# A change to a kernel

A Trainium2 kernel in raw Bass. Each change is traced through the code before it is run; then its result is given, and at the end why.

## The inputs

From the reference program:

~~~python
kernel_name = 'mk_adaln_ffn_d1_seqx_r4_3c47a5'
_drawn_inputs = setup_inputs
def setup_inputs(seed: int=0):
    np.random.seed(seed)
    _w = jnp.asarray
    def _rec_inputs():
        import jax
        import jax.numpy as jnp
        _rk = jax.random.key(seed)
        x = -7.109e-05 + 0.9999 * jax.random.normal(jax.random.fold_in(_rk, 1), (64, 64, 1024), jnp.float32)
        _lenS = 64 - jax.random.randint(jax.random.fold_in(_rk, 7), (64,), 0, max(1, 64 // 4) + 1, jnp.int32)
        _lenS2 = 64 - jax.random.randint(jax.random.fold_in(_rk, 8), (64,), 0, max(1, 64 // 4) + 1, jnp.int32)
        itok_B_0_15 = jax.random.randint(jax.random.fold_in(_rk, 11), (64,), 0, 16, jnp.int32)
        return (x, itok_B_0_15)
    x, itok_B_0_15 = _rec_inputs()
    def _L0_cond_setup():
        import jax, jax.numpy as jnp
        import numpy as np
        NUM_CONDITIONS = 16
        IN_CH = 64
        OUT_CH = 64
        B = 64
        T = 1024
        key = jax.random.key(seed)
        k_x, k_w, k_c = jax.random.split(key, 3)
        x = jax.random.normal(k_x, (B, IN_CH, T), dtype=jnp.float32)
        bound = float(np.sqrt(6.0 / IN_CH))
        weights = jax.random.uniform(k_w, (NUM_CONDITIONS, IN_CH, OUT_CH), dtype=jnp.float32, minval=-bound, maxval=bound)
        condition = jax.random.randint(k_c, (B,), 0, NUM_CONDITIONS, dtype=jnp.int64)
        return {'x': x, 'weights': weights, 'condition': condition}
    _L0_cond_all = _L0_cond_setup()
    _L0_cond_in = {k: v for k, v in _L0_cond_all.items() if k in ('weights',)}
    del _L0_cond_all
    def _L0_ffn_setup():
        import jax, jax.numpy as jnp
        import numpy as np
        import math
        B, S, IN, OUT = (4, 512, 1024, 1024)
        E, R, K = (8, 64, 128)
        SCALE = 64.0 / 64.0
        MULTIPLIER = 1.0
        key = jax.random.key(seed)
        ks = jax.random.split(key, 6)
        return {'x': jax.random.normal(ks[0], (B, S, IN), jnp.float32), 'W_org': jax.random.normal(ks[1], (OUT, IN), jnp.float32) * 0.02, 'lora_down': jax.random.normal(ks[2], (E, IN, R), jnp.float32) * 0.02, 'lora_up': jax.random.normal(ks[3], (E, R, OUT), jnp.float32) * 0.02, 'lora_keys': jax.random.normal(ks[4], (E, K), jnp.float32), 'Wq': jax.random.normal(ks[5], (K, IN), jnp.float32) * 0.02}
    _L0_ffn_all = _L0_ffn_setup()
    _L0_ffn_in = {k: v for k, v in _L0_ffn_all.items() if k in ('W_org', 'lora_down', 'lora_up', 'lora_keys', 'Wq')}
    del _L0_ffn_all
    return {'x': x, 'itok_B_0_15': itok_B_0_15, 'L0_cond_weights': _L0_cond_in['weights'], 'L0_ffn_W_org': _L0_ffn_in['W_org'], 'L0_ffn_lora_down': _L0_ffn_in['lora_down'], 'L0_ffn_lora_up': _L0_ffn_in['lora_up'], 'L0_ffn_lora_keys': _L0_ffn_in['lora_keys'], 'L0_ffn_Wq': _L0_ffn_in['Wq']}
def setup_inputs(seed=0):
    import zlib
    import numpy as np
    out = dict(_drawn_inputs(seed))
    spreads = {}
    factors = {'L0_ffn_lora_keys': 8.0, 'L0_ffn_Wq': 8.0}
    for name, (base, spread) in spreads.items():
        noise = np.random.default_rng([zlib.crc32(name.encode()), seed]).standard_normal(out[name].shape)
        drawn = base * np.exp(spread * noise) if base else spread * noise
        out[name] = jnp.asarray(drawn.astype(out[name].dtype))
    for name, factor in factors.items():
        out[name] = (out[name] * factor).astype(out[name].dtype)
    return out
~~~

## The kernel

This version passes the check below. Parts that the changes do not touch are left out, as marked.

~~~python
from contextlib import ExitStack
import concourse.bass as bass
from concourse import mybir
P = 128
F32 = mybir.dt.float32
F32R = mybir.dt.float32r
I32 = mybir.dt.int32
ALU = mybir.AluOpType
ACT = mybir.ActivationFunctionType
AX = mybir.AxisListType
PASSES = ((0, 0), (1, 0), (0, 1))
P1, P2, P6, P7, P5, P3, P4 = range(7)
# ... lines 13 to 24 left out
):
    B, C, IN = x.shape
    NCOND = cond_w.shape[0]
    OUT = w_org.shape[0]
    E, _, R = lora_down.shape
    K = wq.shape[0]
    ER = E * R
    BT = P // C
    T = B // BT
    NQ = T // 4
    NP = T // 2
    KC = IN // P
    EC = ER // P
    OC = OUT // P
    N = 512
    BQ = 4 * BT
    DP = 4
# ... lines 42 to 47 left out
    down_v = lora_down.rearrange("(n a) (k p) r -> n p (a k) r", n=DP, k=KC)
# ... lines 49 to 53 left out
    with ExitStack() as ctx:
# ... lines 55 to 58 left out
        def sem(name):
            return ctx.enter_context(nc.semaphore(name))
        tu = [at(f"tu_{s}", 28672 * n, [P, NS, 2, N], F32R) for n, s in enumerate("hl")]
        down = [at(f"down_{s}", 57344 + 16384 * n, [P, KC, ER], F32R) for n, s in enumerate("hl")]
        yq = [at(f"yq_{s}", 90112 + 16384 * n, [P, KC, N], F32R) for n, s in enumerate("hl")]
        y_full = at("y_full", 122880, [P, 8, 4, P])
# ... lines 65 to 69 left out
        wq_raw = at("wq_raw", 172032, [P, IN])
# ... lines 71 to 94 left out
        ident = small("ident", [P, P])
        ones_r = small("ones_r", [P, P], F32R)
        gate = small("gate", [P, E, KC])
        keys_sb = small("keys_sb", [E, K])
        keys_t = small("keys_t", [K, E])
# ... lines 100 to 113 left out
        h_ps = psum("h_ps", [P, 2, N])
        x_ps = psum("x_ps", [P, 2, N])
        w_ps = psum("w_ps", [P, 2, N])
        keys_ps = h_ps[:, 0, 0:E]
        gate_ps = h_ps[:, 1, 128:128 + KC * E].rearrange("p (k e) -> p k e", e=E)
        scores = h_ps[:, 1, 0:2 * BQ * E]
        cond_loaded = sem("cond_loaded")
        keys_loaded = sem("keys_loaded")
        x_loaded = [sem(f"x_loaded_{i}") for i in range(4)]
        cw_loaded = [sem(f"cw_loaded_{i}") for i in range(4)]
        down_loaded = [sem(f"down_loaded_{n}") for n in range(DP)]
        wq_loaded = sem("wq_loaded")
        up_loaded = [sem(f"up_loaded_{n}") for n in range(EC)]
# ... lines 127 to 135 left out
        keys_turned = sem("keys_turned")
        keys_ready = sem("keys_ready")
        gate_done = sem("gate_done")
        gate_ready = sem("gate_ready")
        down_hi = sem("down_hi")
        down_lo = [sem(f"down_lo_{n}") for n in range(DP)]
        tu_sum = sem("tu_sum")
        tu_hi = sem("tu_hi")
        tu_lo = sem("tu_lo")
        tu_lo_pool = sem("tu_lo_pool")
        y_done = sem("y_done")
# ... lines 147 to 155 stand in the diff
        z_lo = sem("z_lo")
        scores_done = sem("scores_done")
        scores_ready = sem("scores_ready")
# ... lines 159 to 164 left out
        h_done = sem("h_done")
        g_ready = sem("g_ready")
# ... lines 167 to 172 left out
        r4_ready = sem("r4_ready")
        c11_ready = sem("c11_ready")
        c12_ready = sem("c12_ready")
# ... lines 176 to 200 left out
        def raw_piece(n):
            return down_raw[n][:, :].rearrange("p (a k r) -> p a k r", a=EP, k=KC)
# ... lines 203 to 232 left out
        def _(sp):
            def load_x(t):
                i = t % 4
                if t >= 4:
                    sp.wait_ge(y_done, 2 * (t - 3))
                sp.dma_start(x_sb[:, i, :], x_v[t, :, :]).then_inc(x_loaded[i], 16)
            def load_cw(t):
                i = t % 4
                if t >= 4:
                    sp.wait_ge(cw_ready, t - 3)
# ... lines 243 to 248 stand in the diff
                t, r = n // 2, n % 2
                sp.wait_ge(*copied(n))
                sp.dma_start(y_dram[t // 2, :, 4 * r:4 * r + 4, t % 2, :],
                             y_full[:, n % 8, :, :]).then_inc(y_stored[n % 8], 16)
            def store_r(j, b, ready):
                sp.wait_ge(ready, j + 1)
                sp.dma_start(r_dram[j, :, b, :], blk[j % 2][:, b, :]).then_inc(r_stored[j % 2], 16)
            def load_org(c):
                if c < 4:
                    sp.wait_ge(y_done, 2 * (T - 3 + c))
                else:
                    sp.wait_ge(org_turned, 2 * (c - 3))
                sp.dma_start(x_sb[:, c % 4, :], org_v[c]).then_inc(org_loaded[c % 4], 16)
            def load_yb(p):
                for n in range(4 * p, 4 * p + 4):
                    sp.wait_ge(y_stored[n % 8], 16 * (n // 8 + 1))
# ... lines 265 to 271 left out
            def load_xb(p, h):
                sp.dma_start(blkx[:, h, :, :].rearrange("p n s -> p (n s)"), x_rows[p, h]).then_inc(xb_loaded[h], 16)
            def store_out(p, b, added):
                sp.wait_ge(x_added, 4 * p + added)
                h, n = b // 2, b % 2
                sp.dma_start(out_rows[p, h][:, n * N:(n + 1) * N], blk[p % 3][:, b, :]).then_inc(out_stored[p % 3], 16)
            load_x(0)
            load_x(1)
            sp.wait_ge(cond_loaded, 16)
            sp.wait_ge(first_steps, 1)
            load_cw(0)
# ... lines 283 to 303 stand in the diff
                load_cw(t)
                load_x(t)
            for q in range(NQ):
                j0, j1 = 2 * q, 2 * q + 1
# ... lines 308 to 323 left out
                if q == NQ - 1:
                    for s in (P1, P2, P4):
                        sp.wait_ge(ga_hi[s], NP - 1)
                        sp.wait_ge(ga_lo[s], NP - 1)
                    for s in range(4):
                        sp.wait_ge(s_ready[s], NP - 1)
# ... lines 330 to 346 left out
            for p in range(NP):
                store_out(p, 0, 1)
                store_out(p, 3, 2)
                if p + 2 < NP:
                    if p == 0:
                        sp.wait_ge(tb_hi, 7)
                        sp.wait_ge(tb_lo, 7)
                    else:
                        sp.wait_ge(out_stored[(p - 1) % 3], 64 * ((p - 1) // 3 + 1))
                    load_r(p + 2)
                    for n in (P1, P2, P4):
                        sp.wait_ge(ba_hi[n], p + 1)
                        sp.wait_ge(ba_lo[n], p + 1)
                    for n in range(4):
                        sp.wait_ge(bs_ready[n], p + 1)
# ... lines 362 to 367 left out
                    load_xb(p + 1, 1)
            for i in range(3):
# ... lines 370 to 381 stand in the diff
                if t >= 3:
                    pool.wait_ge(y_done, 2 * (t - 2))
                pool.tensor_copy(cws[:, t % 3, :, :, :],
                                 cw_sb[:, i, :, :].rearrange("p b (d h) -> p b h d", h=2)).then_inc(cw_ready, 1)
            def split_up(n, hi):
                pool.wait_ge(tu_hi, hi)
                pool.tensor_tensor(tu[1][:, n, :, :], TU[n], tu[0][:, n, :, :], ALU.subtract).then_inc(tu_lo_pool, 1)
            def split_down(n):
                pool.wait_ge(down_loaded[n], 16)
                pool.wait_ge(down_hi, n + 1)
                pool.tensor_tensor(down_piece(1, n), raw_piece(n), down_piece(0, n),
                                   ALU.subtract).then_inc(down_lo[n], 1)
# ... lines 394 to 400 left out
            pool.memset(ident[:, :], 0.0).then_inc(first_steps, 1)
            pool.memset(ones_r[:, :].bitcast(F32), 1.0).then_inc(first_steps, 1)
            pool.wait_ge(first_steps, 2)
            pool.affine_select(out=ident[:, :], in_=ident[:, :], compare_op=ALU.not_equal, fill=1.0,
                               base=0, pattern=[[-1, P]], channel_multiplier=1).then_inc(first_steps, 1)
# ... lines 406 to 432 stand in the diff
                add_x(p, 1, o12_ready)
# ... lines 434 to 441 stand in the diff
                for b in range(BT):
                    which = act.value_load(cond_sb[0:1, BT * t + b:BT * t + b + 1], min_val=0, max_val=NCOND - 1)
                    act.dma_start(cw_sb[b * C:(b + 1) * C, t % 4, b, :], cond_w[which, :, :]).then_inc(cw_loaded[t % 4], 16)
            def copy_y(n):
# ... lines 446 to 453 stand in the diff
                t, r = n // 2, n % 2
# ... lines 455 to 462 stand in the diff
            def split_z(q):
                act.wait_ge(z_ready, q + 1)
                copy(zs[:, 0, :], z[:, :], z_hi)
            def exps(q):
                act.wait_ge(sdiff_ready, q + 1)
                nc.scalar.activation(sexp[:, :, :], sdiff[:, :, :], ACT.Exp,
                                     scale=1.0 / (C * float(K) ** 0.5)).then_inc(sexp_ready, 1)
            def hi_block(j, n, h, c):
                act.wait_ge(g_ready, EC * (j // 2) + 2 * c + 2)
                if j == 0 and n == P1:
                    act.wait_ge(down_lo[2], 1)
                    act.wait_ge(down_lo[3], 1)
# ... lines 475 to 477 left out
            def hi_sum(j, n, s):
                act.wait_ge(s_ready[s], j + 1)
                if j >= 1:
                    act.wait_ge(up_done[n], j)
                copy(g_slot(0, n), g_sum(s), ga_hi[n])
            def take_r(j, b, after, ready):
                act.wait_ge(up_done[after], j + 1)
                if j < 2:
                    act.wait_ge(tu_hi, 6 + j)
                    act.wait_ge(tu_lo, 4 + j)
                else:
                    act.wait_ge(r_stored[j % 2], 64 * (j // 2))
                copy(blk[j % 2][:, b, :], x_ps[:, j % 2, :], ready)
            def split_up(n, value):
                act.wait_ge(tu_sum, value)
                copy(tu[0][:, n, :, :], TU[n], tu_hi)
            def split_org(n):
                copy(tb[0][n][:, :, :], TBF[n], tb_hi)
# ... lines 496 to 503 stand in the diff
                if c < 4:
                    copy(org_f[0][0][:, :, c * P:(c + 1) * P], y_ps[:, 0, :].rearrange("p (k n) -> p k n", k=4), org_a)
                else:
                    act.wait_ge(org_turned, 2 * c + 2)
                    copy(org_f[1][1][:, :, (c - 4) * P:(c - 3) * P],
# ... lines 509 to 514 left out
            def b_hi_sum(p, n, s):
# ... lines 516 to 518 left out
                copy(b_slot(0, n), b_sum(s), ba_hi[n])
            act.dma_start(cond_sb[:, :], cond_v).then_inc(cond_loaded, 16)
            act.dma_start(keys_sb[:, :], lora_keys).then_inc(keys_loaded, 16)
            act.wait_ge(cond_loaded, 16)
# ... lines 523 to 554 stand in the diff
                else:
                    take_org(0)
                if q == 0:
                    for m in range(EC):
# ... lines 559 to 564 stand in the diff
                else:
                    take_org(1)
                hi_block(j0, P1, 0, 0)
                hi_sum(j0, P7, 2)
                if q == 0:
                    split_up(P3, 0)
                if more:
                    copy_y(n + 4)
                    copy_y(n + 5)
                else:
                    take_org(2)
# ... lines 576 to 584 stand in the diff
                hi_block(j0, P2, 0, 1)
                if more:
                    copy_y(n + 7)
# ... lines 588 to 638 stand in the diff
                take_r(j1, 3, P5, r4_ready)
                if more:
                    split_y(n + 7)
                else:
                    act.wait_ge(up_done[P7], NP)
                    b_hi_block(0, P1, 0, 0)
                take_r(j1, 1, P3, c12_ready)
            act.wait_ge(up_done[P4], NP)
# ... lines 647 to 670 left out
        def _(dve):
            def sub(dst, a, b, done):
                nc.vector.tensor_tensor(dst, a, b, ALU.subtract).then_inc(done, 1)
            def add(dst, a, b, done):
                nc.vector.tensor_tensor(dst, a, b, ALU.add).then_inc(done, 1)
            def copy_y(n):
                dve.wait_ge(y_done, n + 1)
                nc.vector.tensor_copy(y_full[:, n % 8, :, :],
                                      y_bank(n).rearrange("p (k n) -> p k n", k=4)).then_inc(y_copied_dve, 1)
# ... lines 680 to 693 stand in the diff
                sub(down_piece(1, n), raw_piece(n), down_piece(0, n), down_lo[n])
            def gate_sums(q):
                dve.wait_ge(y_summed, 8 * q + 8)
                nc.vector.tensor_tensor(yg[:, :, :, :],
                                        ysum[:, :, :].rearrange("p k b -> p b k").unsqueeze(2).to_broadcast([P, BQ, E, KC]),
                                        gate[:, :, :].unsqueeze(1).to_broadcast([P, BQ, E, KC]),
                                        ALU.mult).then_inc(yg_ready, 1)
                dve.wait_ge(yg_ready, q + 1)
                if q >= 1:
                    dve.wait_ge(z_hi, q)
                nc.vector.tensor_reduce(z[:, :].rearrange("p (b e) -> p b e", b=BQ), yg[:, :, :, :], AX.X,
                                        ALU.add).then_inc(z_ready, 1)
            def split_z(q):
                dve.wait_ge(z_ready, q + 1)
                dve.wait_ge(z_hi, q + 1)
                sub(zs[:, 1, :], z[:, :], zs[:, 0, :], z_lo)
            def softmax_first(q):
                dve.wait_ge(scores_done, q + 1)
                nc.vector.tensor_reduce(ssb[:, :, :].rearrange("p b e -> p (b e)"),
                                        scores.rearrange("p (h n) -> p n h", h=2), AX.X,
                                        ALU.add).then_inc(scores_ready, 1)
                dve.wait_ge(scores_ready, q + 1)
                nc.vector.tensor_reduce(smax[:, :], ssb[:, :, :], AX.X, ALU.max).then_inc(smax_ready, 1)
                dve.wait_ge(smax_ready, q + 1)
                nc.vector.tensor_tensor(sdiff[:, :, :], ssb[:, :, :],
                                        smax[:, :].unsqueeze(2).to_broadcast([P, BQ, E]),
                                        ALU.subtract).then_inc(sdiff_ready, 1)
            def softmax_last(q):
                dve.wait_ge(sexp_ready, q + 1)
                nc.vector.tensor_reduce(ssum[:, :], sexp[:, :, :], AX.X, ALU.add).then_inc(ssum_ready, 1)
                dve.wait_ge(ssum_ready, q + 1)
                nc.vector.reciprocal(srec[:, :], ssum[:, :]).then_inc(srec_ready, 1)
                dve.wait_ge(srec_ready, q + 1)
                for e in range(2):
                    rows64 = slice(e * R, (e + 1) * R)
                    nc.vector.tensor_tensor(coef[rows64, :, :],
                                            sexp[rows64, :, :].rearrange("p b (m e) -> p m b e", e=2)[:, :, :, e],
                                            srec[rows64, :].unsqueeze(1).to_broadcast([R, EC, BQ]),
                                            ALU.mult).then_inc(coef_ready, 1)
            def scale_h(q, m):
                dve.wait_ge(coef_ready, 2 * q + 2)
                dve.wait_ge(h_done, EC * q + m + 1)
                if q == 0 and m == 0:
                    dve.wait_ge(down_lo[0], 1)
                    dve.wait_ge(down_lo[1], 1)
                if q >= 1:
# ... lines 740 to 746 stand in the diff
            def sum_1(j):
                dve.wait_ge(g_ready, EC * (j // 2) + 4)
                if j >= 1:
                    dve.wait_ge(ga_hi[P5], j)
                    dve.wait_ge(ga_lo[P5], j)
# ... lines 752 to 759 left out
            def sum_3(j):
                dve.wait_ge(g_ready, EC * (j // 2) + 2)
                if j >= 1:
                    dve.wait_ge(ga_hi[P7], j)
                    dve.wait_ge(ga_lo[P7], j)
                sub(g_sum(2), g_block(j, 0, 0), g_block(j, 1, 0), s_ready[2])
            def sum_4(j):
                dve.wait_ge(s_ready[1], j + 1)
                if j >= 1:
                    dve.wait_ge(ga_hi[P3], j)
                    dve.wait_ge(ga_lo[P3], j)
                sub(g_sum(3), g_block(j, 0, 1), g_sum(1), s_ready[3])
            def lo_block(j, n, h, c):
                dve.wait_ge(ga_hi[n], j + 1)
                dve.wait_ge(g_ready, EC * (j // 2) + 2 * c + 2)
                sub(g_slot(1, n), g_block(j, h, c), g_slot(0, n), ga_lo[n])
            def lo_sum(j, n, s):
                dve.wait_ge(ga_hi[n], j + 1)
                dve.wait_ge(s_ready[s], j + 1)
                sub(g_slot(1, n), g_sum(s), g_slot(0, n), ga_lo[n])
            def end_c11(j):
                dve.wait_ge(up_done[P2], j + 1)
                dve.wait_ge(r1_ready, j + 1)
                add(blk[j % 2][:, 0, :], w_ps[:, 0, :], blk[j % 2][:, 0, :], c11_ready)
            def end_c22(j):
                dve.wait_ge(up_done[P7], j + 1)
                dve.wait_ge(r4_ready, j + 1)
                add(blk[j % 2][:, 3, :], w_ps[:, 1, :], blk[j % 2][:, 3, :], c22_ready)
            def end_c21(j):
                dve.wait_ge(up_done[P4], j + 1)
                dve.wait_ge(r2_ready, j + 1)
                add(blk[j % 2][:, 2, :], w_ps[:, 1, :], blk[j % 2][:, 2, :], c21_ready)
            def split_up(n, value):
                dve.wait_ge(tu_hi, value)
                sub(tu[1][:, n, :, :], TU[n], tu[0][:, n, :, :], tu_lo)
            def split_org(n, value):
                dve.wait_ge(tb_hi, value)
                sub(tb[1][n][:, :, :], TBF[n], tb[0][n][:, :, :], tb_lo)
# ... lines 798 to 804 stand in the diff
                                      y_ps[:, 1, :].rearrange("p (k n) -> p k n", k=4)).then_inc(org_b, 1)
            def sum_org(c):
                cols = slice((c - 4) * P, (c - 3) * P)
                dve.wait_ge(org_turned, 2 * c + 1)
                dve.wait_ge(tb_lo, 1)
                b12 = y_ps[:, 0, :].rearrange("p (k n) -> p k n", k=4)
                sub(org_f[0][0][:, :, cols], b12, org_f[0][0][:, :, cols], t1_part)
                dve.wait_ge(org_c, c - 3)
                sub(org_f[0][1][:, :, cols], org_f[1][1][:, :, cols], b12, t3_part)
            def b_sum_1(p):
                dve.wait_ge(yb_loaded[p % 2], 32 * (p // 2 + 1))
                if p >= 1:
                    dve.wait_ge(ba_hi[P5], p)
                    dve.wait_ge(ba_lo[P5], p)
# ... lines 819 to 833 left out
            def b_sum_4(p):
                dve.wait_ge(bs_ready[1], p + 1)
                if p >= 1:
                    dve.wait_ge(ba_hi[P3], p)
                    dve.wait_ge(ba_lo[P3], p)
# ... lines 839 to 855 left out
            def end_o22(p):
                dve.wait_ge(base_done[P7], p + 1)
                dve.wait_ge(b4_ready, p + 1)
                add(blk[p % 3][:, 3, :], w_ps[:, 1, :], blk[p % 3][:, 3, :], o22_ready)
            def end_o21(p):
# ... lines 861 to 916 stand in the diff
                else:
                    take_org(2)
                if q == 0:
# ... lines 920 to 925 stand in the diff
                sum_1(j0)
                sum_2(j0)
                lo_block(j0, P2, 0, 1)
# ... lines 929 to 938 stand in the diff
                    sub(U21, U21, U22, tu_sum)
# ... lines 940 to 984 stand in the diff
            end_c21(NP - 1)
            b_lo_block(0, P2, 0, 1)
            split_org(P3, 3)
# ... lines 988 to 1028 left out
        def _(pe):
            def make_y(n):
# ... lines 1031 to 1038 left out
                elif n >= 8:
                    pe.wait_ge(*copied(n - 2))
                for k in range(4):
                    col = (4 * r + k) * P
                    mm = nc.tensor.matmul(y_bank(n)[:, k * P:(k + 1) * P], x_sb[:, i, col:col + P],
# ... lines 1044 to 1074 stand in the diff
                pe.wait_ge(ga_hi[n], j + 1)
                pe.wait_ge(ga_lo[n], j + 1)
                if j == 0:
                    pe.wait_ge(tu_hi, built)
                    if n in (P2, P3):
# ... lines 1080 to 1082 left out
                for e in range(2):
                    for i, (s, w) in enumerate(PASSES):
                        mm = nc.tensor.matmul(bank, ga[s][:, n, e, :], tu[w][:, n, e, :],
                                              start=(first and e == 0 and i == 0), stop=(e == 1 and i == 2),
                                              skip_group_check=True)
                mm.then_inc(up_done[n], 1)
            def up_1(j):
                if j >= 2:
                    pe.wait_ge(c12_ready, j - 1)
# ... lines 1092 to 1112 left out
            def turn_org(c):
# ... lines 1114 to 1123 left out
                for a in range(2):
                    for k in range(4):
                        col = (4 * a + k) * P
                        mm = nc.tensor.transpose(y_ps[:, a, k * P:(k + 1) * P], x_sb[:, c % 4, col:col + P], ident[:, :])
                    mm.then_inc(org_turned, 1)
            def base_product(p, n, bank, first, built):
# ... lines 1130 to 1134 left out
                for k in range(4):
                    for i, (s, w) in enumerate(PASSES):
                        mm = nc.tensor.matmul(bank, ba[s][n][:, k, :], tb[w][n][:, k, :],
                                              start=(first and k == 0 and i == 0), stop=(k == 3 and i == 2),
                                              skip_group_check=True)
                mm.then_inc(base_done[n], 1)
            def base_1(p):
# ... lines 1142 to 1145 left out
                else:
                    pe.wait_ge(c12_ready, NP)
# ... lines 1148 to 1163 left out
            def base_5(p):
                pe.wait_ge(b2_ready, p + 1)
                base_product(p, P5, x_ps[:, p % 2, :], False, 6)
            def base_3(p):
                pe.wait_ge(b4_ready, p + 1)
                base_product(p, P3, x_ps[:, p % 2, :], False, 3)
            def base_4(p):
# ... lines 1171 to 1200 stand in the diff
                    turn_org(4)
                up_6(j0)
                up_7(j0)
                if not more:
                    turn_org(5)
                up_5(j0)
                up_1(j1)
                if not more:
                    turn_org(6)
                up_3(j0)
                up_4(j0)
# ... lines 1212 to 1219 stand in the diff
                up_3(j1)
                up_4(j1)
# ... lines 1222 to 1249 left out
~~~

## The check

Each version is built for the chip and then run in the instruction-level simulator with its race detector on. The run must end, and the outputs must be finite and agree with the reference within bounds. A version can fail by a data race, a semaphore race, a deadlock, NaN or inf, wrong values, a read of memory that it has not written, or a refusal by the build. The simulator fills memory that was never written with NaN and refuses most reads of bytes that still belong to an earlier tile.

## Change 1, to the kernel above

~~~diff
--- before.py
+++ after.py
@@ -147,9 +147,9 @@
         y_copied = sem("y_copied")
         y_copied_dve = sem("y_copied_dve")
         y_summed = sem("y_summed")
-        y_hi = sem("y_hi")
-        y_lo_dve = sem("y_lo_dve")
-        y_lo_pool = sem("y_lo_pool")
+        y_hi = [sem(f"y_hi_{r}") for r in range(2)]
+        y_lo = [sem(f"y_lo_{r}") for r in range(2)]
+        h_part = sem("h_part")
         yg_ready = sem("yg_ready")
         z_ready = sem("z_ready")
         z_hi = sem("z_hi")
@@ -243,6 +243,8 @@
                 for b in range(BT):
                     which = sp.value_load(cond_sb[0:1, BT * t + b:BT * t + b + 1], min_val=0, max_val=NCOND - 1)
                     sp.dma_start(cw_sb[b * C:(b + 1) * C, i, b, :], cond_w[which, :, :]).then_inc(cw_loaded[i], 16)
+            def load_down(n):
+                sp.dma_start(raw_piece(n).rearrange("p a k r -> p (a k) r"), down_v[n]).then_inc(down_loaded[n], 16)
             def load_up(n):
                 sp.dma_start(up_raw[:, n, :, :].rearrange("p h s -> p (h s)"), up_v[n]).then_inc(up_loaded[n], 16)
             def store_y(n):
@@ -283,21 +285,25 @@
             load_x(2)
             load_cw(2)
             load_x(3)
+            load_down(0)
+            load_down(1)
             sp.dma_start(wq_raw[:, :], wq).then_inc(wq_loaded, 16)
             load_cw(4)
             load_x(4)
+            load_down(2)
+            load_down(3)
             store_y(0)
             store_y(1)
+            load_cw(5)
+            load_x(5)
             load_up(0)
+            load_up(1)
             store_y(2)
             store_y(3)
-            load_up(1)
-            load_cw(5)
-            load_x(5)
+            load_up(2)
+            load_up(3)
             store_y(4)
             store_y(5)
-            load_up(2)
-            load_up(3)
             store_y(6)
             store_y(7)
             for t in (6, 7):
@@ -370,12 +376,10 @@
                 sp.wait_ge(out_stored[i], 64 * ((NP - 1 - i) // 3 + 1))
         @block.gpsimd
         def _(pool):
-            def split_y(n):
-                t = n // 2
-                i = t % 4
-                pool.wait_ge(y_hi, n + 1)
-                pool.tensor_tensor(yq[1][:, 4:8, i * P:(i + 1) * P], y_full[:, n % 8, :, :],
-                                   yq[0][:, 4:8, i * P:(i + 1) * P], ALU.subtract).then_inc(y_lo_pool, 1)
+            def split_y(t):
+                pool.wait_ge(y_hi[1], t + 1)
+                pool.tensor_tensor(yq[1][:, 4:8, t * P:(t + 1) * P], y_full[:, 2 * t + 1, :, :],
+                                   yq[0][:, 4:8, t * P:(t + 1) * P], ALU.subtract).then_inc(y_lo[1], 1)
             def turn_cw(t):
                 i = t % 4
                 pool.wait_ge(cw_loaded[i], 16 * BT * (t // 4 + 1))
@@ -406,27 +410,23 @@
             turn_cw(0)
             turn_cw(1)
             turn_cw(2)
-            split_y(1)
             turn_cw(3)
-            split_y(3)
             turn_cw(4)
-            split_y(5)
-            split_y(7)
+            split_down(1)
+            for t in range(4):
+                split_y(t)
             turn_cw(5)
-            split_down(1)
-            turn_cw(6)
             split_down(2)
             split_down(3)
             for q in range(NQ - 1):
                 if q == 0:
+                    turn_cw(6)
                     split_up(P2, 2)
                     turn_cw(7)
                     split_up(P3, 3)
                 else:
                     for m in range(4):
                         turn_cw(4 * (q + 1) + m)
-                for i in range(4):
-                    split_y(8 * (q + 1) + 2 * i + 1)
             for p in range(NP):
                 add_x(p, 0, o11_ready)
                 add_x(p, 3, o22_ready)
@@ -434,8 +434,6 @@
                 add_x(p, 2, o21_ready)
         @block.scalar
         def _(act):
-            def load_down(n):
-                act.dma_start(raw_piece(n).rearrange("p a k r -> p (a k) r"), down_v[n]).then_inc(down_loaded[n], 16)
             def copy(dst, src, done):
                 nc.scalar.activation(dst, src, ACT.Copy).then_inc(done, 1)
             def load_cw(t):
@@ -446,8 +444,8 @@
                 t, r = n // 2, n % 2
                 act.wait_ge(y_done, n + 1)
                 if n >= 8:
-                    act.wait_ge(y_summed, n - 7)
-                    act.wait_ge((y_lo_dve, y_lo_pool)[r], t - 3)
+                    act.wait_ge(y_summed, max(n - 7, 8))
+                    act.wait_ge(y_lo[r], t - 3)
                     act.wait_ge(y_stored[n % 8], 16 * (n // 8))
                 copy(y_full[:, n % 8, :, :], y_bank(n).rearrange("p (k n) -> p k n", k=4), y_copied)
             def split_y(n):
@@ -455,8 +453,8 @@
                 i = t % 4
                 act.wait_ge(*copied(n))
                 if n >= 8:
-                    act.wait_ge(h_done, EC * (n // 8))
-                copy(yq[0][:, 4 * r:4 * r + 4, i * P:(i + 1) * P], y_full[:, n % 8, :, :], y_hi)
+                    act.wait_ge(*((h_part, n // 8) if r == 0 else (h_done, EC * (n // 8))))
+                copy(yq[0][:, 4 * r:4 * r + 4, i * P:(i + 1) * P], y_full[:, n % 8, :, :], y_hi[r])
             def split_down(n):
                 act.wait_ge(down_loaded[n], 16)
                 copy(down_piece(0, n), raw_piece(n), down_hi)
@@ -496,8 +494,8 @@
             def take_org(c):
                 act.wait_ge(org_turned, 2 * c + 1)
                 if c == 0:
-                    act.wait_ge(y_lo_dve, T)
-                    act.wait_ge(y_lo_pool, T)
+                    act.wait_ge(y_lo[0], T)
+                    act.wait_ge(y_lo[1], T)
                     act.wait_ge(y_summed, 2 * T)
                     for n in range(8):
                         act.wait_ge(y_stored[n], 16 * NQ)
@@ -523,32 +521,25 @@
             act.wait_ge(first_steps, 1)
             load_cw(1)
             load_cw(3)
-            load_down(0)
-            load_down(1)
             copy_y(0)
             split_y(0)
-            split_y(1)
             copy_y(2)
             split_y(2)
-            split_y(3)
-            split_down(0)
             copy_y(4)
             split_y(4)
-            split_y(5)
-            load_down(2)
+            split_down(0)
             copy_y(6)
             split_y(6)
-            split_y(7)
-            load_down(3)
             split_down(1)
-            split_z(0)
+            for t in range(4):
+                split_y(2 * t + 1)
             split_down(2)
-            exps(0)
             split_down(3)
             for q in range(NQ):
                 j0, j1 = 2 * q, 2 * q + 1
                 n = 8 * (q + 1)
                 more = q < NQ - 1
+                split_z(q)
                 if more:
                     copy_y(n)
                     copy_y(n + 1)
@@ -559,6 +550,7 @@
                         act.wait_ge(up_loaded[m], 16)
                     split_up(P1, 0)
                     split_up(P2, 0)
+                exps(q)
                 if more:
                     copy_y(n + 2)
                     copy_y(n + 3)
@@ -576,9 +568,11 @@
                 if q == 0:
                     split_up(P6, 3)
                     split_up(P7, 3)
-                if q == 0:
                     split_up(P5, 3)
                 if more:
+                    split_y(n)
+                    split_y(n + 2)
+                    split_y(n + 4)
                     copy_y(n + 6)
                 else:
                     take_org(3)
@@ -588,51 +582,43 @@
                 hi_sum(j0, P6, 1)
                 hi_sum(j0, P5, 0)
                 take_r(j0, 0, P1, r1_ready)
-                hi_sum(j0, P3, 3)
-                if more:
-                    split_y(n)
+                if more:
+                    split_y(n + 6)
                     if q == 0:
                         split_up(P4, 4)
                 else:
                     act.wait_ge(org_a, 4)
                     split_org(P1)
                 hi_block(j1, P1, 0, 0)
+                hi_sum(j0, P3, 3)
                 take_r(j0, 2, P6, r2_ready)
                 hi_block(j0, P4, 1, 1)
-                if more:
-                    split_y(n + 1)
-                else:
+                if not more:
                     take_org(4)
+                take_r(j0, 3, P5, r4_ready)
                 hi_sum(j1, P6, 1)
-                take_r(j0, 3, P5, r4_ready)
-                if more:
-                    split_y(n + 2)
-                    split_z(q + 1)
-                else:
+                if not more:
                     take_org(5)
                 hi_block(j1, P2, 0, 1)
                 take_r(j1, 0, P1, r1_ready)
                 hi_sum(j1, P5, 0)
+                take_r(j0, 1, P3, c12_ready)
+                if more:
+                    split_y(n + 1)
+                hi_sum(j1, P7, 2)
                 if more:
                     split_y(n + 3)
-                take_r(j0, 1, P3, c12_ready)
-                hi_sum(j1, P7, 2)
-                if more:
-                    split_y(n + 4)
                 else:
                     take_org(6)
                     act.wait_ge(org_b, 4)
                     split_org(P2)
                 hi_sum(j1, P3, 3)
                 take_r(j1, 2, P6, r2_ready)
-                if more:
-                    split_y(n + 5)
-                else:
+                if not more:
                     take_org(7)
                 hi_block(j1, P4, 1, 1)
                 if more:
-                    split_y(n + 6)
-                    exps(q + 1)
+                    split_y(n + 5)
                 else:
                     act.wait_ge(org_c, 4)
                     split_org(P3)
@@ -680,14 +666,17 @@
             def sum_y(n):
                 t, r = n // 2, n % 2
                 dve.wait_ge(*copied(n))
+                if n >= 8:
+                    dve.wait_ge(yg_ready, n // 8)
                 nc.vector.tensor_reduce(ysum[:, 4 * r:4 * r + 4, BT * (t % 4):BT * (t % 4) + BT],
                                         y_full[:, n % 8, :, :].rearrange("p k (b d) -> p k b d", b=BT),
                                         AX.X, ALU.add).then_inc(y_summed, 1)
             def split_y(n):
-                i = (n // 2) % 4
-                dve.wait_ge(y_hi, n + 1)
-                sub(yq[1][:, 0:4, i * P:(i + 1) * P], y_full[:, n % 8, :, :],
-                    yq[0][:, 0:4, i * P:(i + 1) * P], y_lo_dve)
+                t, r = n // 2, n % 2
+                i = t % 4
+                dve.wait_ge(y_hi[r], t + 1)
+                sub(yq[1][:, 4 * r:4 * r + 4, i * P:(i + 1) * P], y_full[:, n % 8, :, :],
+                    yq[0][:, 4 * r:4 * r + 4, i * P:(i + 1) * P], y_lo[r])
             def split_down(n):
                 dve.wait_ge(down_loaded[n], 16)
                 dve.wait_ge(down_hi, n + 1)
@@ -740,7 +729,7 @@
                     for n in ((P1,), (P2, P4))[m // 2]:
                         dve.wait_ge(ga_hi[n], 2 * q)
                 nc.vector.tensor_tensor(g32[:, :, m, :].rearrange("p w (b d) -> p w b d", d=C),
-                                        h_ps[:, m % 2, :].rearrange("p (w b d) -> p w b d", w=2, d=C),
+                                        (x_ps, h_ps)[m // 2][:, m % 2, :].rearrange("p (w b d) -> p w b d", w=2, d=C),
                                         coef[:, m, :].rearrange("p (w b) -> p w b", w=2).unsqueeze(3).to_broadcast(
                                             [P, 2, BQ // 2, C]),
                                         ALU.mult).then_inc(g_ready, 1)
@@ -798,7 +787,7 @@
             def take_org(c):
                 dve.wait_ge(org_turned, 2 * c + 2)
                 if c == 0:
-                    dve.wait_ge(y_lo_pool, T)
+                    dve.wait_ge(y_lo[1], T)
                     for n in range(8):
                         dve.wait_ge(y_stored[n], 16 * NQ)
                 nc.vector.tensor_copy(org_f[1][0][:, :, c * P:(c + 1) * P],
@@ -861,56 +850,57 @@
                 dve.wait_ge(base_done[P4], p + 1)
                 dve.wait_ge(b2_ready, p + 1)
                 add(blk[p % 3][:, 2, :], w_ps[:, 1, :], blk[p % 3][:, 2, :], o21_ready)
+            dve.wait_ge(keys_turned, 1)
+            nc.vector.tensor_copy(keys_t[:, :], keys_ps).then_inc(keys_ready, 1)
             for i in range(4):
                 copy_y(2 * i + 1)
                 split_y(2 * i)
-                if i == 1:
+                if i == 2:
                     split_down(0)
-                elif i < 3:
-                    sum_y(2 * i)
-            dve.wait_ge(keys_turned, 1)
-            nc.vector.tensor_copy(keys_t[:, :], keys_ps).then_inc(keys_ready, 1)
-            for n in (1, 2, 3, 5, 6, 7):
+            for n in range(8):
                 sum_y(n)
             dve.wait_ge(gate_done, 1)
             nc.vector.tensor_copy(gate[:, :, :].rearrange("p e k -> p k e"), gate_ps).then_inc(gate_ready, 1)
             dve.wait_ge(gate_ready, 1)
-            gate_sums(0)
-            split_z(0)
-            softmax_first(0)
-            softmax_last(0)
             for q in range(NQ):
                 j0, j1 = 2 * q, 2 * q + 1
                 n = 8 * (q + 1)
                 more = q < NQ - 1
                 if q > 0:
                     end_c21(j0 - 1)
-                scale_h(q, 0)
+                gate_sums(q)
+                if q > 0:
+                    split_y(n - 3)
+                    split_y(n - 1)
+                split_z(q)
                 if more:
                     sum_y(n)
                     sum_y(n + 1)
                 else:
                     take_org(0)
-                scale_h(q, 1)
-                sum_3(j0)
-                lo_block(j0, P1, 0, 0)
-                lo_sum(j0, P7, 2)
                 if q == 0:
                     split_up(P1, 1)
                     dve.wait_ge(tu_lo, 1)
                     sub(U11, U12, U11, tu_sum)
+                softmax_first(q)
+                softmax_last(q)
+                scale_h(q, 0)
+                scale_h(q, 1)
                 if more:
                     sum_y(n + 2)
                     sum_y(n + 3)
                 else:
                     take_org(1)
+                sum_3(j0)
+                lo_block(j0, P1, 0, 0)
+                lo_sum(j0, P7, 2)
+                sum_3(j1)
                 if q == 0:
                     dve.wait_ge(tu_sum, 1)
                     sub(U12, U22, U12, tu_sum)
                     dve.wait_ge(tu_lo_pool, 2)
                     dve.wait_ge(tu_sum, 2)
                     sub(U22, U22, U11, tu_sum)
-                scale_h(q, 2)
                 if more:
                     sum_y(n + 4)
                     sum_y(n + 5)
@@ -920,6 +910,11 @@
                     split_up(P6, 4)
                     split_up(P7, 5)
                     split_up(P5, 6)
+                if more:
+                    split_y(n)
+                    split_y(n + 2)
+                    split_y(n + 4)
+                scale_h(q, 2)
                 scale_h(q, 3)
                 if not more:
                     take_org(3)
@@ -929,10 +924,10 @@
                 lo_sum(j0, P6, 1)
                 sum_4(j0)
                 lo_sum(j0, P5, 0)
-                end_c11(j0)
                 if more:
                     sum_y(n + 6)
                     sum_y(n + 7)
+                end_c11(j0)
                 lo_sum(j0, P3, 3)
                 if q == 0:
                     dve.wait_ge(tu_sum, 3)
@@ -940,45 +935,35 @@
                     split_up(P4, 7)
                 lo_block(j1, P1, 0, 0)
                 if more:
-                    split_y(n)
+                    split_y(n + 6)
                 else:
                     split_org(P1, 1)
                 sum_1(j1)
                 sum_2(j1)
-                sum_3(j1)
                 lo_block(j0, P4, 1, 1)
-                if more:
-                    gate_sums(q + 1)
-                else:
+                end_c22(j0)
+                if not more:
                     sum_org(4)
-                end_c22(j0)
                 lo_sum(j1, P6, 1)
                 lo_block(j1, P2, 0, 1)
-                if more:
-                    split_z(q + 1)
-                else:
+                sum_4(j1)
+                if not more:
                     sum_org(5)
-                sum_4(j1)
+                end_c21(j0)
                 lo_sum(j1, P5, 0)
                 if more:
-                    split_y(n + 2)
-                end_c21(j0)
+                    split_y(n + 1)
                 lo_sum(j1, P7, 2)
+                if more:
+                    split_y(n + 3)
+                else:
+                    sum_org(6)
+                end_c11(j1)
+                lo_sum(j1, P3, 3)
+                lo_block(j1, P4, 1, 1)
                 if not more:
-                    sum_org(6)
-                lo_sum(j1, P3, 3)
-                if more:
-                    split_y(n + 4)
-                    softmax_first(q + 1)
-                end_c11(j1)
-                lo_block(j1, P4, 1, 1)
-                if more:
-                    split_y(n + 6)
-                else:
                     sum_org(7)
                 end_c22(j1)
-                if more:
-                    softmax_last(q + 1)
             split_org(P2, 2)
             dve.wait_ge(up_done[P7], NP)
             b_lo_block(0, P1, 0, 0)
@@ -1044,31 +1029,44 @@
                                           cws[:, t % 3, :, :, :].rearrange("p b h d -> p (b h d)"),
                                           start=True, stop=True)
                 mm.then_inc(y_done, 1)
-            def make_h(q, m):
-                if m == 1:
-                    pe.wait_ge(gate_ready, 1)
-                    pe.wait_ge(scores_ready, q + 1)
-                if EC * q + m >= 2:
-                    pe.wait_ge(g_ready, EC * q + m - 1)
-                if q == 0:
-                    pe.wait_ge(down_hi, m + 1)
-                    pe.wait_ge(down_lo[m], 1)
+            def make_h(q, a, r):
+                bank = (x_ps, h_ps)[a]
+                pe.wait_ge(y_hi[r], 4 * q + 4)
+                pe.wait_ge(y_lo[r], 4 * q + 4)
+                if r == 0:
+                    if a == 0:
+                        pe.wait_ge(c12_ready, 2 * q)
+                    else:
+                        pe.wait_ge(scores_ready, q + 1)
+                        pe.wait_ge(g_ready, EC * q)
+                for m in range(2):
+                    if q == 0 and r == 0:
+                        pe.wait_ge(down_hi, 2 * a + m + 1)
+                        pe.wait_ge(down_lo[2 * a + m], 1)
+                    col = (2 * a + m) * P
+                    for k in range(4 * r, 4 * r + 4):
+                        for i, (s, w) in enumerate(PASSES):
+                            mm = nc.tensor.matmul(bank[:, m, :], down[w][:, k, col:col + P], yq[s][:, k, :],
+                                                  start=(k == 0 and i == 0), stop=(k == KC - 1 and i == 2),
+                                                  skip_group_check=True)
+                    if r == 1:
+                        mm.then_inc(h_done, 1)
+                if a == 1 and r == 0:
+                    mm.then_inc(h_part, 1)
+            def make_gate():
+                pe.wait_ge(keys_ready, 1)
+                pe.wait_ge(wq_loaded, 16)
                 for k in range(KC):
-                    if m == 0 and k == 0:
-                        pe.wait_ge(y_hi, 8 * q + 7)
-                        pe.wait_ge(y_lo_dve, 4 * q + 4)
-                    if m == 0 and k == 4:
-                        pe.wait_ge(y_hi, 8 * q + 8)
-                        pe.wait_ge(y_lo_pool, 4 * q + 4)
-                    for i, (s, w) in enumerate(PASSES):
-                        mm = nc.tensor.matmul(h_ps[:, m % 2, :], down[w][:, k, m * P:(m + 1) * P], yq[s][:, k, :],
-                                              start=(k == 0 and i == 0), stop=(k == KC - 1 and i == 2))
-                mm.then_inc(h_done, 1)
+                    mm = nc.tensor.matmul(gate_ps[:, k, :], wq_raw[:, k * P:(k + 1) * P], keys_t[:, :],
+                                          start=True, stop=True)
+                mm.then_inc(gate_done, 1)
             def make_scores(q):
                 pe.wait_ge(z_hi, q + 1)
                 pe.wait_ge(z_lo, q + 1)
                 if q >= 1:
                     pe.wait_ge(g_ready, EC * q)
+                else:
+                    pe.wait_ge(gate_ready, 1)
                 nc.tensor.matmul(scores, ones_r[:, :], zs[:, :, :].rearrange("p h n -> p (h n)"),
                                  start=True, stop=True).then_inc(scores_done, 1)
             def up_product(j, n, bank, first, built):
@@ -1171,30 +1169,27 @@
                 pe.wait_ge(o22_ready, p + 1)
                 base_product(p, P4, w_ps[:, 1, :], False, 7)
             pe.wait_ge(first_steps, 4)
+            pe.wait_ge(keys_loaded, 16)
+            nc.tensor.transpose(keys_ps, keys_sb[:, :], ident[0:E, 0:E]).then_inc(keys_turned, 1)
             for n in range(8):
                 make_y(n)
-                if n == 3:
-                    pe.wait_ge(keys_loaded, 16)
-                    nc.tensor.transpose(keys_ps, keys_sb[:, :], ident[0:E, 0:E]).then_inc(keys_turned, 1)
-            pe.wait_ge(keys_ready, 1)
-            pe.wait_ge(wq_loaded, 16)
-            for k in range(KC):
-                mm = nc.tensor.matmul(gate_ps[:, k, :], wq_raw[:, k * P:(k + 1) * P], keys_t[:, :],
-                                      start=True, stop=True)
-            mm.then_inc(gate_done, 1)
             for q in range(NQ):
                 j0, j1 = 2 * q, 2 * q + 1
                 n = 8 * (q + 1)
                 more = q < NQ - 1
-                for m in range(EC):
-                    make_h(q, m)
-                    if q == 0 and m == 0:
-                        make_scores(0)
-                    if more:
-                        make_y(n + 2 * m)
-                        make_y(n + 2 * m + 1)
-                    else:
-                        turn_org(m)
+                for a in range(2):
+                    for r in range(2):
+                        m = 2 * a + r
+                        make_h(q, a, r)
+                        if m == 0 and q == 0:
+                            make_gate()
+                        if m == 1:
+                            make_scores(q)
+                        if more:
+                            make_y(n + 2 * m)
+                            make_y(n + 2 * m + 1)
+                        else:
+                            turn_org(m)
                 up_1(j0)
                 up_2(j0)
                 if not more:
@@ -1212,8 +1207,6 @@
                 if not more:
                     turn_org(7)
                 up_6(j1)
-                if more:
-                    make_scores(q + 1)
                 up_2(j1)
                 up_5(j1)
                 up_7(j1)
~~~

### Trace

1. The hunks, in the diff's order.
- Semaphores: `y_hi` and `y_lo` become pairs indexed by half r, and `h_part` is new.
- SP: takes over `load_down`; the `load_up` calls and `load_cw(5)`/`load_x(5)` move.
- Pool: `split_y(t)` handles only t = 0..3, odd halves; `turn_cw` and `split_down` are reordered.
- ACT: `copy_y` and `split_y` waits change. In the loop, `split_z(q)` and `exps(q)` come at the head, the `split_y` calls move, and `hi_sum(j0, P3, 3)` moves below `hi_block(j1, P1, 0, 0)`.
- DVE: `sum_y` gains a `yg_ready` wait, `scale_h` reads `x_ps` for m = 0, 1, the softmax comes inside iteration q, and sum_3(j1), end_c22, end_c21 and end_c11 move.
- PE: `make_h(q, a, r)` fills two banks in two halves, `make_gate` is a function, and `make_scores(q)` follows `make_h(q, 0, 1)`.

2. Semaphore pair `y_lo[1]`. Pool raises it for t = 0..3, then DVE for n = 9, 11, 13, 15 and so on. Could a wait be met by either engine's increments? DVE's first needs `y_hi[1]` at 5, so ACT's `split_y(9)`, which waits `h_done` at 4. That follows `make_h(0, *, 1)`, which waited `y_lo[1]` at 4. Pool's four are complete before any DVE increment. Closed.

3. Overwriting `yq`. Even halves wait `h_part` at q+1. It is raised on the last matmul of `make_h(q, 1, 0)`, the last reader of k = 0..3. For q = 0 the value is 1. Odd halves wait `h_done` at 4(q+1), raised by the r = 1 calls. PE matmuls complete in program order according to the Trainium skill's TensorE page, so one increment covers the earlier ones. The later DVE write of `yq[1]` waits for `y_hi[r]` and inherits the order. Closed.

4. PSUM of the new `make_h`. For a = 0, m = 0 and 1 open groups in the two `x_ps` banks with `start` at k == 0, so neither clears the other's bits. Between r = 0 and r = 1 come `make_y` (`turn_org` when `more` is false) and, for q = 0, `make_gate`, which writes `h_ps` bank 1. `x_ps` is not touched. Entry for q = 1 waits `c12_ready` at 2, the last `take_r` of iteration 0. The next writer of `x_ps`, `up_1(j0)`, needs `ga_hi[P1]`, hence `g_ready` at 4q+2, so both `scale_h` reads are complete. This closes on `hi_block`'s wait.

5. `h_ps`. Scores occupy columns 0..127 of bank 1. `make_h(q, 1, 0)` waits `scores_ready` at q+1 and `g_ready` at 4q. For q = 0, `make_scores` waits `gate_ready`, so DVE has finished reading `gate_ps` in that bank. `keys_ps` was read before `keys_ready`, which `make_gate` waits on. No bank conflict follows.

6. Softmax at the head. For q = 0, DVE runs `gate_sums(0)` (needs `y_summed` 8, given by the loop `for n in range(8)`), ACT's `split_z(0)` raises `z_hi`, and DVE's raises `z_lo`. PE makes scores, then DVE `softmax_first`, ACT `exps(0)`, DVE `softmax_last`. On ACT only `copy_y(8)`, `copy_y(9)` and the two `split_up` calls stand before `exps(0)`. `split_up(P1, 0)` waits for nothing from DVE. `copy_y(9)` needs `y_lo[1]` at 1 from Pool. No cycle here.

7. sum_3(j1) moved early. It waits `ga_hi[P7]` and `ga_lo[P7]` at j1. ACT's `hi_sum(j0, P7, 2)` and DVE's `lo_sum(j0, P7, 2)` both come before it and supply value 1 for q = 0. The source blocks are c = 0 and covered by `g_ready` 4q+2. Closed.

8. The `tu_sum` chain at q = 0. DVE increments it with `sub(U11, U12, U11, tu_sum)` (1), `sub(U12, ...)` (2), `sub(U22, ...)` (3), and `sub(U21, U21, U22, tu_sum)` (4). ACT's `split_up(P6, 3)`, `split_up(P7, 3)` and `split_up(P5, 3)` need 3, which DVE reaches before `scale_h(0, 2)`. Those are met.

9. ACT's `split_up(P4, 4)` executes `act.wait_ge(tu_sum, value)` with 4. Is anything that ACT still owes needed before DVE's fourth increment? DVE's order after `sum_4(j0)` is `lo_sum(j0, P5, 0)`, `sum_y(14)`, `sum_y(15)`, `end_c11(0)`, `lo_sum(j0, P3, 3)`, then `dve.wait_ge(tu_sum, 3)` and the U21 subtraction. `lo_sum` begins `dve.wait_ge(ga_hi[n], j + 1)`: `ga_hi[P3]` at 1.

10. Who raises `ga_hi[P3]`? `hi_sum(j0, P3, 3)` on ACT, by `copy(g_slot(0, n), g_sum(s), ga_hi[n])`; the other P3 call is for j1, later still. In the new ACT order it follows `take_r(j0, 0, P1, r1_ready)`, `split_y(14)`, `split_up(P4, 4)` and `hi_block(j1, P1, 0, 0)`. Before the change it preceded `split_up(P4, 4)`.

11. The cycle with values: ACT sits at `tu_sum >= 4` with the semaphore at 3. DVE sits at `ga_hi[P3] >= 1` with it at 0. Each queue is in program order, so neither passes its wait. Could another engine supply either? Pool's `split_up` raises `tu_lo_pool`, and PE raises neither. The DVE region in question is printed in full by the diff and has no further `tu_sum` increment. The suspicion stays open and becomes a failure.

12. Is the stall certain, not dependent on timing? `split_up(P4, 4)` is under `if more` and `if q == 0`. T = B // BT = 64 // 2 = 32 and NQ = 8, so q = 0 always has `more`. Both lines run on every schedule.

13. Other moved waits, briefly. SP's `load_down` now precedes `wq` and needs nothing, and ACT's `split_down(0)` gets its data. The addresses of `down_raw` and `up_raw` are left out, so earlier loads are not judged. `sum_y(8)` needs `yg_ready` 1, given by `gate_sums(0)`. DVE's `split_y(9)` and later ones are past the stall.

14. Weighing: the split semaphores, shared `x_ps` and `h_part` all close. The move of `hi_sum(j0, P3, 3)` below `split_up(P4, 4)` closes a loop between ACT and DVE in the first iteration, on every schedule. The forecast is a deadlock at q = 0.

Verdict before the run: it deadlocks (chance of passing: 3 in 100).

### Result

The version deadlocked.

~~~text
DeadlockException: Deadlock detected!
simulate(): machine quiescent with 7 timeline(s) still parked — deadlock:
  Core 0: ACT waits for DVE, DVE waits for ACT.
  Core 0: ACT is stuck at I-2289 (Activation, kernel.py:438): tu_sum (Sem154) is 3 and must be >= 4. DVE I-3760 (TensorTensor, kernel.py:659) would add 1, but comes 2 instructions after I-3757, where DVE is stuck.
  Core 0: DVE is stuck at I-3757 (EventSemaphore, just before kernel.py:659): ga_hi_5 (Sem190) is 0 and must be >= 1. ACT I-2294 (Activation, kernel.py:438) would add 1, but comes 3 instructions after I-2289, where ACT is stuck; 15 more instructions would add to it.
  Core 0: PE is stuck at I-6258 (EventSemaphore, just before kernel.py:1083): r2_ready (Sem207) is 0 and must be >= 1. ACT I-2298 (Activation, kernel.py:438) would add 1, but comes 5 instructions after I-2289, where ACT is stuck; 15 more instructions would add to it.
  Core 0: PL is stuck at I-1853 (TensorCopy, kernel.py:388): y_done (Sem158) is 16 and must be >= 18. PE I-6383 (Matmult, kernel.py:1028) would add 1, but comes 102 instructions after I-6258, where PE is stuck; 47 more instructions would add to it.
  Core 0: SP is stuck at I-487 (DMACopy, kernel.py:257): c22_ready (Sem212) is 0 and must be >= 1. DVE I-3782 (TensorTensor, kernel.py:661) would add 1, but comes 15 instructions after I-3757, where DVE is stuck; 15 more instructions would add to it.
~~~

## Trying a fix

Steps 9 to 11 found this fault: ACT is parked in `split_up(P4, 4)` with `tu_sum` at 3 of 4, DVE before its U21 subtraction with `ga_hi_5`, that is `ga_hi[P3]`, at 0 of 1. The repair must put ACT's `hi_sum(j0, P3, 3)` ahead of `split_up(P4, 4)`.

~~~diff
--- before.py
+++ after.py
@@ -585,6 +585,4 @@
                 if more:
                     split_y(n + 6)
-                    if q == 0:
-                        split_up(P4, 4)
                 else:
                     act.wait_ge(org_a, 4)
@@ -592,4 +590,6 @@
                 hi_block(j1, P1, 0, 0)
                 hi_sum(j0, P3, 3)
+                if q == 0:
+                    split_up(P4, 4)
                 take_r(j0, 2, P6, r2_ready)
                 hi_block(j0, P4, 1, 1)
~~~

`hi_sum(j0, P3, 3)` needs `sum_4(j0)`, which DVE finishes before its stall, so DVE can raise `tu_sum` to 4. ACT then raises `tu_hi` to 7 for DVE's `split_up(P4, 7)`, before `take_r(j1, ...)` and `up_4(j0)` need it. The order `hi_block(j1, P1, 0, 0)` before `hi_sum` stays. The remaining risk is a second fault hidden by the stall, chiefly in left-out addresses or waits; the printed queues show none. Chance of passing: 83 in 100.

The patched version deadlocked.

~~~text
DeadlockException: Deadlock detected!
simulate(): machine quiescent with 6 timeline(s) still parked — deadlock:
  Core 0: DVE waits for ACT, ACT waits for PE, PE waits for DVE.
  Core 0: DVE is stuck at I-4980 (TensorTensor, kernel.py:661): r4_ready (Sem208) is 14 and must be >= 15. ACT I-3219 (Activation, kernel.py:438) would add 1, but comes 1 instruction after I-3218, where ACT is stuck; 1 more instruction would add to it.
  Core 0: ACT is stuck at I-3218 (EventSemaphore, just before kernel.py:438): up_done_4 (Sem203) is 14 and must be >= 15. PE I-8331 (Matmult, kernel.py:1083) would add 1, but comes 15 instructions after I-8314, where PE is stuck; 1 more instruction would add to it.
[cut]
~~~

### A second try, on top of the first

The first fault is gone; the run reaches the last iteration, where a deadlock it hid shows. DVE waits at `end_c22(j0)`, j0 = 14, for `r4_ready` at 15. ACT's `take_r(j0, 3, P5, r4_ready)` would raise it but waits for `up_done_4`, P5, at 15. PE is 15 instructions before the end of `up_5(j0)`, which places it in or at `turn_org(5)`. The rest of the message is cut and the waits of `turn_org` are left out; likely PE waits until `sum_org(4)` has read `y_ps`. The change moved `sum_org(4)` below `end_c22(j0)`, so DVE cannot reach it. The repair must put `sum_org(4)` first; PE's order stays. Elsewhere `sum_org(5)` precedes `end_c21(j0)`, and nothing DVE awaits before `sum_org(6)` follows `turn_org(7)`.

~~~diff
--- before.py
+++ after.py
@@ -942,7 +942,7 @@
                 sum_2(j1)
                 lo_block(j0, P4, 1, 1)
-                end_c22(j0)
                 if not more:
                     sum_org(4)
+                end_c22(j0)
                 lo_sum(j1, P6, 1)
                 lo_block(j1, P2, 0, 1)
~~~

`sum_org(4)` needs `turn_org(4)`, `tb_lo` at 1 and ACT's `take_org(4)`, all of which come before `up_5(j0)` in their queues. PE can then pass `turn_org(5)` and run `up_5(j0)`, and ACT raises `r4_ready` to 15 for `end_c22(j0)`. Iterations with `more` keep their order. The risk is a later fault, in the left-out loads or in the base product that no run has reached; the tail of the printed queues closes. Chance of passing: 85 in 100.

The patched version passed the check.

The run confirms that both reorderings together end the two deadlocks; the first hunk alone deadlocked, the second was not run alone, and the patched version was not run on a chip. The patch cures both faults. It gives up the change's place for `sum_org(4)` and issues `split_up(P4, 4)` later. The first try's "the printed queues show none" gave no warning of the second fault, and the second try guessed at the left-out waits of `turn_org`. The first try's "must" is too strict: the printed waits also allow DVE's U21 subtraction, with its wait for `tu_sum` at 3, to stand before `lo_sum(j0, P3, 3)` (not run).

## Why change 1 failed

An in-order queue cannot pass a wait whose increment depends on a later instruction of the same queue; the rule comes from the code's waits and queue order. Before the change, ACT issued `hi_sum(j0, P3, 3)` ahead of `split_up(P4, 4)`.

The second fault obeys the same rule through a third queue. Before the change `sum_org(4)` stood ahead of `end_c22(j0)`, so DVE finished with `y_ps` before it waited for a result that PE makes after `turn_org(5)`. The waits of `turn_org` are left out, but the passing run bears this reading out. These calls run only when `more` is false, so the fault shows only at q = 7.

The Trainium skill's page on debugging hangs lists unsatisfiable semaphore waits as a cause of kernel hangs, so a chip would hang too (not run).

The trace in hindsight. The forecast was right about the deadlock at q = 0. Steps 9 to 12 decided it and hold, except for the wording of step 11 below.
The trace missed the second fault: step 1 lists the move of `end_c22`, and no later step follows it into the last iteration.
Step 6 is false in "only `copy_y(8)`, `copy_y(9)` and the two `split_up` calls stand before `exps(0)`": `split_z(0)` and the four waits `act.wait_ge(up_loaded[m], 16)` stand there too.
Step 11 is false in "printed in full by the diff": `sum_1(j0)`, `sum_2(j0)`, `lo_block(j0, P2, 0, 1)` and the U21 subtraction stand only in the kernel listing; its conclusion that there is no further `tu_sum` increment holds.
Step 13 is false in "`load_down` now precedes `wq`": that holds for pieces 0 and 1, while 2 and 3 follow it.
Step 4 names `up_1(j0)` as the next writer of `x_ps`, whose product call is left out. Step 13 says the raw buffers' addresses are left out. The patched version shares both places, so the simulator raised no objection there.

To carry over. When a change moves one call past another on an in-order queue, list what each semaphore's remaining increment waits for on the other engines, and check that the call which now comes later in the queue is not one that the increment awaited by the earlier call depends on, directly or through another engine. Do this for the last iteration's branch as well as the first's.
